# Second-phase block pipeline: layer-norm statistics batched over four blocks, with the Pool and Activation stage offsets shifted to match

A Trainium2 kernel in raw Bass, reviewed for correctness before it was run.

## The reference

~~~python
import numpy as np
import jax
import jax.numpy as jnp
def _softmax(x, axis=-1):
    return jax.nn.softmax(x, axis=axis)
def _gelu(x):
    return jax.nn.gelu(x, approximate=True)
def _silu(x):
    return jax.nn.silu(x)
def _sigmoid(x):
    return jax.nn.sigmoid(x)
def _layernorm(x, axis=-1, eps=1e-05):
    m = jnp.mean(x, axis=axis, keepdims=True)
    v = jnp.var(x, axis=axis, keepdims=True)
    return (x - m) / jnp.sqrt(v + eps)
def _scatter_add(tgt, idx, src, axis=0):
    return tgt.at[idx].add(src)
def _segment_sum(src, seg, n):
    return jax.ops.segment_sum(src, seg, n)
kernel_name = 'mk_seq_postln_d1_jaxref_r8_eb6085'
def setup_inputs(seed: int=0):
    np.random.seed(seed)
    _w = jnp.asarray
    def _L0_attn_setup():
        import jax, jax.numpy as jnp
        import numpy as np
        MAX_DIST = 8
        GUIDANCE_WEIGHT = 0.4
        EPS_MAG = 1e-06
        EPS_COS = 1e-08
        EPS_WSUM = 1e-08
        key = jax.random.key(seed)
        k1, k2 = jax.random.split(key)
        embeddings = jax.random.normal(k1, (4, 256, 128), dtype=jnp.float32)
        guidance_trajectories = jax.random.normal(k2, (64, 128), dtype=jnp.float32)
        return {'embeddings': embeddings, 'guidance_trajectories': guidance_trajectories}
    _L0_attn_in = _L0_attn_setup()
    def _L0_ffn_setup():
        import jax, jax.numpy as jnp
        import numpy as np
        B, S, D, F, E = (4, 256, 128, 512, 8)
        LN_EPS = 1e-05
        key = jax.random.key(seed)
        ks = jax.random.split(key, 6)
        sc = 0.02
        return {'x': jax.random.normal(ks[0], (B, S, D), dtype=jnp.float32), 'Wr': jax.random.normal(ks[1], (D, E), dtype=jnp.float32) * sc, 'br': jnp.zeros((E,), jnp.float32), 'ln_g': jnp.ones((D,), jnp.float32), 'ln_b': jnp.zeros((D,), jnp.float32), 'W1': jax.random.normal(ks[2], (E, D, F), dtype=jnp.float32) * sc, 'b1': jnp.zeros((E, F), jnp.float32), 'W2': jax.random.normal(ks[3], (E, F, D), dtype=jnp.float32) * sc, 'b2': jnp.zeros((E, D), jnp.float32)}
    _L0_ffn_in = _L0_ffn_setup()
    _d = {'L0_attn_embeddings': _L0_attn_in['embeddings'], 'L0_attn_guidance_trajectories': _L0_attn_in['guidance_trajectories'], 'L0_ffn_Wr': _L0_ffn_in['Wr'], 'L0_ffn_br': _L0_ffn_in['br'], 'L0_ffn_ln_g': _L0_ffn_in['ln_g'], 'L0_ffn_ln_b': _L0_ffn_in['ln_b'], 'L0_ffn_W1': _L0_ffn_in['W1'], 'L0_ffn_b1': _L0_ffn_in['b1'], 'L0_ffn_W2': _L0_ffn_in['W2'], 'L0_ffn_b2': _L0_ffn_in['b2']}
    _x0 = _d['L0_attn_embeddings']
    _d['L0_attn_embeddings'] = jax.random.normal(jax.random.fold_in(jax.random.key(seed), 1), (16, 256, 128), dtype=_x0.dtype)
    del _x0
    return _d
def reference(L0_attn_embeddings, L0_attn_guidance_trajectories, L0_ffn_Wr, L0_ffn_br, L0_ffn_ln_g, L0_ffn_ln_b, L0_ffn_W1, L0_ffn_b1, L0_ffn_W2, L0_ffn_b2):
    def _L0_attn_ref(embeddings, guidance_trajectories):
        import jax, jax.numpy as jnp
        import numpy as np
        MAX_DIST = 8
        GUIDANCE_WEIGHT = 0.4
        EPS_MAG = 1e-06
        EPS_COS = 1e-08
        EPS_WSUM = 1e-08
        B, S, D = embeddings.shape
        W = min(MAX_DIST, S - 1)
        diffs = embeddings[:, 1:, :] - embeddings[:, :-1, :]
        pos = jnp.arange(S)[:, None]
        k = jnp.arange(W)[None, :]
        idx = pos - W + k
        valid = (idx >= 0) & (pos >= 1)
        windows = diffs[:, jnp.clip(idx, 0, S - 2), :]
        w = jnp.minimum(pos, W)
        j = k - (W - w)
        lin = jnp.where(w > 1, 0.1 + 0.9 * j / jnp.maximum(w - 1, 1), 0.1)
        pos_weights = jnp.where(valid, lin, 0.0).astype(embeddings.dtype)
        mag = jnp.linalg.norm(windows, axis=-1, keepdims=True)
        is_valid_mag = mag > EPS_MAG
        normed = jnp.where(is_valid_mag, windows / jnp.where(is_valid_mag, mag, 1.0), 0.0)
        mag_weights = jnp.tanh(mag * 2.0)
        combined = pos_weights[None, :, :, None] * mag_weights
        g_norm = jnp.linalg.norm(guidance_trajectories, axis=-1)
        a_norm = jnp.linalg.norm(normed, axis=-1)
        dots = jnp.einsum('bswd,gd->bswg', normed, guidance_trajectories)
        sims = dots / (jnp.maximum(a_norm, EPS_COS)[..., None] * jnp.maximum(g_norm, EPS_COS))
        g_weights = jax.nn.softmax(sims * 2.0, axis=-1)
        influence = jnp.einsum('bswg,gd->bswd', g_weights, guidance_trajectories)
        blended = (1.0 - GUIDANCE_WEIGHT) * normed + GUIDANCE_WEIGHT * influence
        weight_sum = jnp.maximum(combined.sum(axis=2), EPS_WSUM)
        trajectories = (blended * combined).sum(axis=2) / weight_sum
        return trajectories
    def _L0_ffn_ref(x, Wr, br, ln_g, ln_b, W1, b1, W2, b2):
        import jax, jax.numpy as jnp
        import numpy as np
        B, S, D, F, E = (4, 256, 128, 512, 8)
        LN_EPS = 1e-05
        tokens_shape = x.shape[:-1]
        xt = x.reshape(-1, x.shape[-1])
        router_logits = xt @ Wr + br
        router_probs = jax.nn.softmax(router_logits, axis=-1)
        gates = jnp.max(router_probs, axis=-1, keepdims=True)
        idx = jnp.argmax(router_probs, axis=-1)
        onehot = jax.nn.one_hot(idx, E, dtype=xt.dtype)
        mu = jnp.mean(xt, axis=-1, keepdims=True)
        var = jnp.mean(jnp.square(xt - mu), axis=-1, keepdims=True)
        xn = (xt - mu) * jax.lax.rsqrt(var + LN_EPS) * ln_g + ln_b
        h = jnp.einsum('te,td,edf->tf', onehot, xn, W1) + b1[idx]
        h = jax.nn.relu(h)
        y = jnp.einsum('te,tf,efd->td', onehot, h, W2) + b2[idx]
        y = y * gates
        return y.reshape(tokens_shape + (y.shape[-1],))
    x = L0_attn_embeddings
    x = _layernorm(x + _L0_attn_ref(x, L0_attn_guidance_trajectories), axis=-1)
    x = _layernorm(x + _L0_ffn_ref(x, L0_ffn_Wr, L0_ffn_br, L0_ffn_ln_g, L0_ffn_ln_b, L0_ffn_W1, L0_ffn_b1, L0_ffn_W2, L0_ffn_b2), axis=-1)
    return x
_drawn_inputs = setup_inputs
def setup_inputs(seed=0):
    import zlib
    import numpy as np
    out = dict(_drawn_inputs(seed))
    spreads = {'L0_ffn_br': (0.0, 0.376),
     'L0_ffn_ln_g': (1.0, 0.6),
     'L0_ffn_ln_b': (0.0, 0.8),
     'L0_ffn_b1': (0.0, 0.8),
     'L0_ffn_b2': (0.0, 0.463)}
    factors = {'L0_ffn_Wr': 2.717, 'L0_ffn_W1': 4.831, 'L0_ffn_W2': 3.854}
    for name, (base, spread) in spreads.items():
        noise = np.random.default_rng([zlib.crc32(name.encode()), seed]).standard_normal(out[name].shape)
        drawn = base * np.exp(spread * noise) if base else spread * noise
        out[name] = jnp.asarray(drawn.astype(out[name].dtype))
    for name, factor in factors.items():
        out[name] = (out[name] * factor).astype(out[name].dtype)
    return out
~~~

## The kernel before

This version passed the check below.

Parts that the change does not touch are left out, as marked.

~~~python
from contextlib import ExitStack
import numpy as np
import concourse.bass as bass
from concourse import mybir
F32 = mybir.dt.float32
F16 = mybir.dt.float16
BF16 = mybir.dt.bfloat16
I32 = mybir.dt.int32
ALU = mybir.AluOpType
ACT = mybir.ActivationFunctionType
AX = mybir.AxisListType
P = 128
B, S, D = 16, 256, 128
T = B * S
E, FF = 8, 512
FC = FF // P
G = 64
W = 8
NT = 4
NU = T // (NT * P)
REG = T + P
PADROW = E * REG
NB = (T + E * (P - 1)) // P
ROW = D + 4
UN = 8
GR = 2
NB1, U1 = 16, 6
NB2 = NB - NB1
READ_1, TABLE_1, READ_2, TABLE_2 = 1, 8, 9, 18
LN_EPS = 1e-5
EPS_MAG, EPS_COS, EPS_WSUM, GUIDE = 1e-6, 1e-8, 1e-8, 0.4
POW2_MASK = 0x7F800000
ROOT_MAGIC = 0x5F3759DF
C_BAND = 0
C_ID = C_BAND + 4 * P
C_LT = C_ID + P
C_REG = C_LT + P
C_REV = C_REG + E
C_BLK = C_REV + E
C_TOK = C_BLK + NB
C_EID = C_TOK + NU * NT
C_N = C_EID + 1
def constants():
    c = np.zeros((P, C_N), np.float32)
    for s in range(1, S):
        w = min(s, W)
        for j in range(w):
            i = s - w + j
            v = np.float32(0.1) + np.float32(0.9) * np.float32(j) / np.float32(max(w - 1, 1)) if w > 1 else 0.1
            c[i // 2, C_BAND + (2 * (i % 2) + s % 2) * P + s // 2] = v
    c[:, C_ID:C_ID + P] = np.eye(P)
    c[:, C_LT:C_LT + P] = np.triu(np.ones((P, P)), 1)
    c[:, C_REG:C_REG + E] = np.arange(E) * REG
    c[:, C_REV:C_REV + E] = E - np.arange(E)
    c[:, C_BLK:C_BLK + NB] = np.arange(NB)
    p = np.arange(P)
    for u in range(NU):
        for k in range(NT):
            c[:, C_TOK + u * NT + k] = (2 * u + k // 2) * S + 2 * p + k % 2
    c[:, C_EID] = np.where((p % 32 < E) & (p < 96), p % 32, -1)
    return c
def build(nc, x, guide, wr, br, ln_g, ln_b, w1, b1, w2, b2, cst, rows, out):
    with ExitStack() as ctx:
        def sb(name, shape, dt=F32):
            return ctx.enter_context(nc.sbuf_tensor(name, shape, dt))
        def sem(name):
            return ctx.enter_context(nc.semaphore(name))
        bank = [ctx.enter_context(nc.psum_tensor(f"bank{i}", [P, 512], F32)) for i in range(8)]
        C = sb("C", [P, C_N])
        lt16 = sb("lt16", [P, P], BF16)
        ones16 = sb("ones16", [P, P], BF16)
        ones = sb("ones", [P, P])
        gd = sb("gd", [G, D])
        gdn = sb("gdn", [G, D])
        gdT = sb("gdT", [P, G])
        gdz = sb("gdz", [G, D + 1])
        gst = sb("gst", [G, 4])
        epsc = sb("epsc", [P, 1])
        tiny = sb("tiny", [P, 1])
        warm = sb("warm", [P, 2])
        Wr = sb("Wr", [P, E])
        brb = sb("brb", [P, E])
        gb = sb("gb", [P, 2])
        gbs = sb("gbs", [P, 2])
        W1 = sb("W1", [P, E, FF])
        W2 = sb("W2", [P, E, FC, D])
        W1h = sb("W1h", [P, E, FF], F16)
        W1l = sb("W1l", [P, E, FF], F16)
        W2hl = sb("W2hl", [P, E, FC, 2 * D], F16)
        bias = sb("bias", [96, FF + D])
        bias_r = sb("bias_r", [96, FF + D])
        bias_m = sb("bias_m", [96, FF + D], BF16)
        bias3 = sb("bias3", [96, FF + D], BF16)
        sums = sb("sums", [P, 16])
        most = sb("most", [P, 2])
        junk = sb("junk", [P, 2 * FF], BF16)
        norms = sb("norms", [P, 8])
        roots = sb("roots", [P, 12])
        scl = sb("scl", [P, 16])
        X = sb("X", [P, B, 2, D])
        XN = sb("XN", [P, B, D])
        Dd = [sb(f"Dd{i}", [P, 2, 2, D]) for i in range(3)]
        sq = sb("sq", [P, NT, D])
        N = [sb(f"N{i}", [P, NT, D]) for i in range(2)]
        V = [sb(f"V{i}", [P, NT, D + 1]) for i in range(3)]
        nT = sb("nT", [P, NT * P])
        ET = [sb(f"ET{i}", [G, NT * P]) for i in range(2)]
        sumsq_in = [sb(f"sumsq_in{i}", [P, NT]) for i in range(2)]
        guarded = sb("guarded", [P, NT])
        rmag = [sb(f"rmag{i}", [P, NT]) for i in range(2)]
        vars_ = [sb(f"vars{i}", [P, 2, NT]) for i in range(2)]
        rstd = [sb(f"rstd{i}", [P, 2, NT]) for i in range(2)]
        both = sb("both", [P, NT])
        half = sb("minus_half", [P, NT])
        square = sb("square", [P, 2, NT])
        guess = sb("guess", [P, 2, NT])
        st = [sb(f"st{i}", [P, 12, NT]) for i in range(3)]
        Y = [sb(f"Y{i}", [P, NT, D]) for i in range(2)]
        bn = sb("bn", [P, NT, 6])
        mv = [sb(f"mv{i}", [P, NT, 2]) for i in range(2)]
        R = [sb(f"R{i}", [P, NT, ROW]) for i in range(NU)]
        xT = sb("xT", [P, NT * P])
        lg = sb("lg", [P, NT, E])
        ex = sb("ex", [P, NT, E])
        oh = sb("oh", [P, NT, E])
        oh16 = sb("oh16", [P, NT, E], BF16)
        carry = sb("carry", [P, E])
        carry16 = sb("carry16", [P, E], BF16)
        rt = sb("rt", [P, 4, NT])
        place = [sb(f"place{i}", [P, NT], I32) for i in range(NU)]
        full = sb("full", [P, E])
# ... lines 132 to 149 left out
        XR = [sb(f"XR{i}", [P, ROW]) for i in range(UN)]
# ... lines 151 to 160 left out
        bn2 = [sb(f"bn2{i}", [P, 6]) for i in range(UN)]
        mv2 = [sb(f"mv2{i}", [P, GR, 2]) for i in range(UN // GR)]
        sd = [sb(f"sd{i}", [P, 3, GR]) for i in range(UN // GR)]
        OUT = [sb(f"OUT{i}", [P, D]) for i in range(UN)]
        ld = {n: sem("ld_" + n) for n in ("cst", "guide", "small", "x0", "x1", "x2", "x3", "w1", "w2", "bias", "gb")}
# ... lines 166 to 172 left out
        padded = sem("padded")
        every = {n: sem("every_" + n) for n in "token xs xh xl hl z xT_ps xt h_ps hh y_ps z0 bn mv sd rec shift out".split()}
        seen = sem("seen")
        row_loaded = [sem(f"row_loaded{i}") for i in range(UN)]
# ... lines 177 to 188 left out
        MAG, INV, CN, MT, Q, ZI, WI, SS, RV, VP, WR = range(11)
        def after(eng, signal, count):
            if not isinstance(count, int) or count > 0:
                eng.wait_ge(signal, count)
        def steps(stages):
            hi = max(lead for lead, _ in stages)
            lo = min(lead for lead, _ in stages)
# ... lines 196 to 201 left out
        def members(count, k):
            n = count(0) * UN + k
            return n % GR + 1 if n % GR == GR - 1 or n == NB - 1 else 0
        def group(count, k):
            return (count(0) * UN + k) // GR + 1
        def pads(eng, first, n):
            at = [eng.alloc_register(f"pad_row{first + e}") for e in range(n)]
# ... lines 209 to 213 left out
        def _(sp):
# ... lines 215 to 243 left out
            sp.wait_ge(s["tabled"], TABLE_1)
            for i in range(U1 // 2):
                sp.wait_ge(scattered[i], 16 * NT * 2)
            held_row = [sp.alloc_register(f"row{i}") for i in range(2 * UN)]
            row = {}
            def load_rows(first):
                n, half = min(UN, NB - first), first // UN % 2 * UN
                sp.load(held_row[half:half + n], blk_row[0:1, first:first + n])
                for j in range(n):
                    row[first + j] = sp.snap(held_row[half + j], min_val=0, max_val=PADROW)
            def load(count, k):
                after(sp, every["z0"], blocks(count(-1), k))
                after(sp, every["token"], blocks(count(-1), k))
                sp.dma_start(XR[k][:, :], rows[bass.ds(row[count(0) * UN + k], P), :]).then_inc(row_loaded[k], 16)
            load_rows(0)
            load_rows(UN)
            for b in range(NB):
                if b == UN:
                    sp.wait_ge(s["tabled"], READ_2)
                    pads(sp, 0, E // 2)
                    pads(sp, E // 2, E // 2)
                if b == NB1:
                    sp.wait_ge(s["tabled"], TABLE_2)
                    sp.wait_ge(padded, 16 * (E + 1))
                    sp.wait_ge(scattered[3], 16 * NT * 2)
                    load_rows(NB1)
                if b > NB1 and b % UN == UN // 2 and b + UN // 2 < NB:
                    load_rows(b + UN // 2)
                load(lambda d, turn=b // UN: turn + d, b % UN)
            for k in range(UN):
                sp.wait_ge(stored[k], 16 * (NB // UN + (k < NB % UN)))
        @block.gpsimd
        def _(pool):
            pool.memset(bias[:, :], 0.0)
            pool.memset(carry[:, :], 0.0)
            pool.memset(carry16[:, :], 0.0)
            pool.memset(padt[:, :], 0.0)
            pool.memset(sums[:, :], 0.0)
            pool.memset(used_end[:, 0:1], 0.0)
            pool.memset(first[:, E:E + 1], float(PADROW))
            pool.memset(epsc[:, :], LN_EPS)
            pool.memset(tiny[:, :], 1e-36)
            pool.memset(half[:, :], -0.5)
            for i in range(NU):
                pool.memset(R[i][:, :, D + 3:D + 4], 0.0)
            pool.memset(ones[:, :], 1.0)
            pool.memset(ones16[:, :], 1.0)
            pool.memset(gdz[:, D:D + 1], 1.0).then_inc(s["zeroed"], 1)
            pool.wait_ge(s["zeroed"], 1)
            pool.memset(padt[:, D + 2:D + 3].bitcast(I32), T).then_inc(s["pads_ready"], 1)
            def mag_roots(u):
                pool.wait_ge(s["sumsq"], u + 1)
                if u >= 2:
                    pool.wait_ge(s["mags"], u - 1)
                pool.tensor_tensor(rmag[u % 2][:, :], guarded[:, :], half[:, :], ALU.pow).then_inc(s["rmag"], 1)
            def std_roots(u):
                pool.wait_ge(s["vars"], u + 1)
                pool.tensor_tensor(rstd[u % 2][:, :, :], vars_[u % 2][:, :, :], half[:, :].unsqueeze(1).to_broadcast([P, 2, NT]), ALU.pow).then_inc(s["rstd"], 1)
            def tokens():
                for u in range(NU):
                    a = pool.tensor_copy(R[u][:, :, D + 2].bitcast(I32), C[:, C_TOK + u * NT:C_TOK + (u + 1) * NT])
                a.then_inc(s["tokens"], 1)
            def weight_roots():
                pool.wait_ge(s["roots_in"], 1)
                pool.tensor_tensor(roots[:, 0:4], norms[:, 0:4], half[:, :], ALU.pow).then_inc(s["roots"], 1)
            def scatter(u):
                pool.wait_ge(s["placed"], u + 1)
                pool.wait_ge(s["x1"], u + 1)
                pool.wait_ge(s["both"], 2 * u + 2)
                if u == 0:
                    pool.wait_ge(s["tokens"], 1)
                for k in range(NT):
                    pool.indirect_dma_start(
                        out=rows[:, :], out_offset=bass.IndirectOffsetOnAxis(ap=place[u][:, k:k + 1], axis=0),
                        in_=R[u][:, k, :], in_offset=None).then_inc(scattered[u // 2], 16)
            pool.wait_ge(s["guide_sq"], 1)
            pool.tensor_scalar(gst[:, 1:2], gst[:, 0:1], EPS_COS ** 2, None, ALU.max).then_inc(s["guide_sq"], 1)
            pool.wait_ge(s["guide_sq"], 2)
            pool.tensor_tensor(gst[:, 2:3], gst[:, 1:2], half[0:G, 0:1], ALU.pow).then_inc(s["guide_norm"], 1)
            pool.wait_ge(ld["cst"], 16)
            for i in range(-1, NU + 4):
                if i + 1 < NU:
                    mag_roots(i + 1)
                if i == 1:
                    tokens()
                if 2 <= i < NU:
                    std_roots(i - 2)
                if i == 5:
                    weight_roots()
                if i >= 4:
                    scatter(i - 4)
            def token(count, k):
                pool.wait_ge(row_loaded[k], count(1) * 16)
                pool.nop().then_inc(seen, 1)
                after(pool, stored[k], count(0) * 16)
                pool.nop().then_inc(seen, 1)
                pool.tensor_scalar(cg[k][:, :], XR[k][:, D:D + 1], scl[:, 3:4], None, ALU.mult)
                pool.tensor_copy(tok[k][:, :], XR[k][:, D + 2:D + 3].bitcast(I32)).then_inc(every["token"], 1)
            def store(count, k):
                pool.wait_ge(every["token"], blocks(count(0), k))
                pool.wait_ge(every["out"], blocks(count(0), k))
                pool.nop().then_inc(seen, 1)
                pool.indirect_dma_start(
                    out=out[:, :], out_offset=bass.IndirectOffsetOnAxis(ap=tok[k][:, 0:1], axis=0),
                    in_=OUT[k][:, :], in_offset=None, bounds_check=T - 1, oob_is_err=False).then_inc(stored[k], 16)
            steps([(-4, store), (3, token)])
        @block.tensor
        def _(pe):
            def spin(ps, n):
                for _ in range(n):
                    pe.matmul(ps, ones16[:, :], ones16[:, :].unsqueeze(1).to_broadcast([P, 4, P]), start=True, stop=True)
            pe.wait_ge(s["guided"], 1)
            pe.wait_ge(ld["cst"], 16)
            pe.transpose(log_ps[:, 128:128 + G], gdn[:, :], ident[0:G, 0:G]).then_inc(s["guideT_ps"], 1)
            def infl(u):
                pe.wait_ge(s["ET"], u + 1)
                if u >= 1:
                    pe.wait_ge(s["V"], u)
                if u == 4:
                    pe.wait_ge(s["sums"], 5)
                    pe.wait_ge(s["gains"], 1)
                    pe.matmul(sums_ps, ones[:, :], sums[:, :], start=True, stop=True).then_inc(s["sums_ps"], 1)
                for k in range(NT):
                    m = pe.matmul(tile_of(infl_ps, k), ET[u % 2][:, k * P:(k + 1) * P], gdz[:, :], start=True, stop=True)
                m.then_inc(s["infl_ps"], 1)
            def xT_(u):
                pe.wait_ge(s["x1"], u + 1)
                if u >= 1:
                    pe.wait_ge(s["xT_sb"], u)
                for k in range(NT):
                    m = pe.transpose(xT_ps[:, k * P:(k + 1) * P], R[u][:, k, 0:D], ident)
                m.then_inc(s["xT_ps"], 1)
            def nT_(u):
                if u >= 1:
                    pe.wait_ge(s["nT_sb"], u)
                    spin(nT_ps[:, :], 1)
                pe.wait_ge(s["n"], u + 1)
                for k in range(NT):
                    m = pe.transpose(nT_ps[:, k * P:(k + 1) * P], N[u % 2][:, k, :], ident)
                m.then_inc(s["nT_ps"], 1)
            def traj(u):
                if u >= 1:
                    pe.wait_ge(s["nT_sb"], min(u + 2, NU))
                    spin(nT_ps[:, :], 3)
                    pe.wait_ge(s["y"], u)
                pe.wait_ge(s["V"], u + 1)
                for k in range(NT):
                    for a in range(2):
                        m = pe.matmul(tile_of(traj_ps, k), band[a][k % 2], V[u % 3][:, 2 * (k // 2) + a, :],
                                      start=a == 0, stop=a == 1)
                m.then_inc(s["traj_ps"], 1)
            def logits(u):
                pe.wait_ge(s["xT_sb"], u + 1)
                if u == 0:
                    pe.wait_ge(s["guideT"], 1)
                    pe.wait_ge(ld["small"], 32)
                if u >= 1:
                    pe.wait_ge(s["shifted"], u)
                if u >= 1:
                    pe.wait_ge(s["slots"], u)
                if u == U1:
                    pe.wait_ge(s["counted"], U1)
                    pe.matmul(log_ps[:, 300:300 + E], ones16[:, :], carry16[:, :], start=True, stop=True).then_inc(s["tot_ps"], 1)
                pe.wait_ge(s["nT_sb"], min(u + 4, NU))
                for k in range(NT):
                    if k in (0, 2) and u < NU - 2:
                        spin(nT_ps[:, :], 1)
                    m = pe.matmul(log_ps[:, k * E:(k + 1) * E], xT[:, k * P:(k + 1) * P], Wr[:, :], start=True, stop=True)
                m.then_inc(s["logits_ps"], 1)
            def sims(u):
                pe.wait_ge(s["nT_sb"], u + 1)
                if u == 0:
                    pe.wait_ge(s["guideT"], 1)
                if u >= 1:
                    pe.wait_ge(s["ET"], u)
                pe.matmul(sims_ps[0:G, :], gdT[:, :], nT[:, :], start=True, stop=True).then_inc(s["sims_ps"], 1)
            def rank(u):
                pe.wait_ge(s["onehot"], u + 1)
                if u >= 1:
                    pe.wait_ge(s["counted"], u)
                pe.matmul(rank_ps, lt16[:, :], oh16[:, :, :], start=True, stop=False)
                pe.matmul(rank_ps, ones16[:, :], carry16[:, :].unsqueeze(1).to_broadcast([P, NT, E]), start=False, stop=False)
                for k in range(1, NT):
                    m = pe.matmul(rank_ps[:, k * E:], ones16[:, :], oh16[:, 0:NT - k, :], start=False, stop=k == NT - 1)
                m.then_inc(s["rank_ps"], 1)
            for i in range(0, NU + 4):
                if i == NU:
                    pe.wait_ge(s["nT_sb"], NU)
                if i < NU:
                    nT_(i)
                if i >= 4:
                    rank(i - 4)
                if 3 <= i <= NU + 2:
                    xT_(i - 3)
                if i < NU:
                    sims(i)
                elif i < NU + 3:
                    spin(nT_ps[:, :], 0)
                if 3 <= i <= NU + 2:
                    logits(i - 3)
                if 1 <= i <= NU:
                    traj(i - 1)
                if i < NU:
                    infl(i)
                elif i < NU + 3:
                    spin(nT_ps[:, :], 0)
            spin(nT_ps[:, :], 5)
            pe.wait_ge(s["counted"], NU)
            pe.matmul(log_ps[:, 300:300 + E], ones16[:, :], carry16[:, :], start=True, stop=True).then_inc(s["tot_ps"], 1)
            pe.wait_ge(s["tabled"], READ_2)
            def b_xT(count, k):
# ... lines 455 to 484 left out
            def b_y(count, k):
# ... lines 486 to 496 left out
                m.then_inc(every["y_ps"], 1)
            steps([(1, b_h), (4, b_xT), (0, b_next), (0, b_y)])
        @block.scalar
        def _(act):
# ... lines 501 to 526 left out
            def et(u):
                act.wait_ge(s["sims_ps"], u + 1)
                if u >= 2:
                    act.wait_ge(s["infl_ps"], u - 1)
                act.activation(ET[u % 2][:, :], sims_ps[0:G, :], ACT.Exp, scale=2.0).then_inc(s["ET"], 1)
            def x1(u):
                act.wait_ge(s["x1c"], u + 1)
                for k in range(NT):
                    a = act.activation(R[u][:, k, 0:D], Y[u % 2][:, k, :], ACT.Identity,
                                       scale=rstd[u % 2][:, 0, k:k + 1], bias=st[u % 3][:, WR, k:k + 1])
                a.then_inc(s["x1"], 1)
            def xT_(u):
                act.wait_ge(s["xT_ps"], u + 1)
                if u >= 1:
                    act.wait_ge(s["logits_ps"], u)
                act.activation(xT[:, :], xT_ps[:, :], ACT.Identity).then_inc(s["xT_sb"], 1)
            def rexp(u):
                act.wait_ge(s["shifted"], u + 1)
                act.activation(ex[:, :, :], lg[:, :, :], ACT.Exp).then_inc(s["exped"], 1)
            def squares(w, q):
                if q == 0:
                    act.wait_ge(ld["w1" if w is W1 else "w2"], 16)
                act.activation(junk[:, :], w[:, 2 * q:2 * q + 2], ACT.Square, accum_out=sums[:, (8 if w is W1 else 4) + q:(9 if w is W1 else 5) + q])
                act.drain()
                if q % 2:
                    act.nop().then_inc(s["sums"], 1)
            def squares_bias():
                act.wait_ge(ld["bias"], 96)
                act.wait_ge(ld["gb"], 32)
                act.activation(junk[0:96, 0:FF], bias[:, 0:FF], ACT.Square, accum_out=sums[0:96, 12:13])
                act.drain()
                act.nop().then_inc(s["sums"], 1)
                act.activation(sums[:, 13:15], gb[:, :], ACT.Square).then_inc(s["sums"], 1)
            def weights_hi(q):
                act.wait_ge(s["scaling"], 6)
                e = 2 * q
                act.activation(W1h[:, e:e + 2, :], W1[:, e:e + 2, :], ACT.Identity, scale=scl[:, 1:2])
                act.activation(W2hl[:, e:e + 2, :, 0:D], W2[:, e:e + 2, :, :], ACT.Identity,
                               scale=scl[:, 2:3]).then_inc(s["split_hi"], 1)
            for i in range(-1, NU + 3):
                if i + 1 < 4:
                    sumsq(i + 1)
                if 0 <= i < NU:
                    nT_(i)
                if 3 <= i <= NU + 2:
                    xT_(i - 3)
                if 3 <= i and i + 1 < NU:
                    sumsq(i + 1)
                if i in (NU - 1, NU):
                    weights_hi(i - NU + 1)
                if i == 0:
                    tanh(1)
                if 1 <= i < 3:
                    squares(W1, 2 * i - 2)
                    squares(W1, 2 * i - 1)
                if 0 <= i < NU:
                    et(i)
                if i == 3:
                    squares_bias()
                    squares(W2, 0)
                if i == 4:
                    squares(W2, 1)
                if 0 <= i < NU:
                    np_(i)
                if i != 0 and i + 1 < NU:
                    tanh(i + 1)
                if i == NU + 2:
                    weights_hi(3)
                if i >= 3:
                    rexp(i - 3)
                if 2 <= i <= NU + 1:
                    x1(i - 2)
                if i == NU + 1:
                    weights_hi(2)
                if i == 7:
                    act.wait_ge(s["scales_w"], 1)
                    act.activation(bias3[:, :], bias[:, :], ACT.Identity).then_inc(s["bias_hi"], 1)
                if i == 8:
                    act.wait_ge(s["bias_rest"], 1)
                    act.activation(bias_m[:, :], bias_r[:, :], ACT.Identity)
                    act.activation(bias3[32:64, :], bias_r[32:64, :], ACT.Identity).then_inc(s["bias_hi"], 1)
            act.activation(warm[:, 1:2], epsc[:, :], ACT.Sqrt)
            def b_xs(count, k):
                act.wait_ge(row_loaded[k], count(1) * 16)
                act.activation(xs[k][:, :], XR[k][:, 0:D], ACT.Identity, scale=XR[k][:, D + 1:D + 2]).then_inc(every["xs"], 1)
            def b_xt(count, k):
                act.wait_ge(every["xT_ps"], blocks(count(0), k))
                act.activation(xt[k][:, :], bank[7 * (k % 2)][:, 0:P], ACT.Identity, scale=gbs[:, 0:1], bias=gbs[:, 1:2]).then_inc(every["xt"], 1)
            def b_xh(count, k):
                act.wait_ge(every["xt"], blocks(count(0), k))
                act.activation(xh[k][:, :], xt[k][:, :], ACT.Identity).then_inc(every["xh"], 1)
            def b_hh(count, k):
                act.wait_ge(every["token"], blocks(count(0), k))
                act.wait_ge(every["h_ps"], blocks(count(0), k))
                act.activation(hh[k][:, :], bank[1 + k % 4][:, :], ACT.Relu).then_inc(every["hh"], 1)
            def b_sd(count, k):
                n = members(count, k)
                if n:
                    act.wait_ge(every["mv"], blocks(count(0), k))
                    act.activation(sd[k // GR][:, 0, 0:n], mv2[k // GR][:, 0:n, 1], ACT.Sqrt, bias=epsc[:, 0:1]).then_inc(every["sd"], 1)
            def b_fin(count, k):
                after(act, stored[k], count(0) * 16)
                act.wait_ge(every["shift"], group(count, k))
                scale, shift = (sd[k // GR][:, row, k % GR:k % GR + 1] for row in (1, 2))
                act.activation(OUT[k][:, :], z[k][:, :], ACT.Identity, scale=scale, bias=shift).then_inc(every["out"], 1)
            steps([(5, b_xs), (1, b_hh), (-4, b_fin), (4, b_xt), (-2, b_sd), (4, b_xh)])
        @block.vector
        def _(dve):
            tt, ts, stt = dve.tensor_tensor, dve.tensor_scalar, dve.scalar_tensor_tensor
            dve.wait_ge(ld["guide"], 16)
            dve.wait_ge(s["zeroed"], 1)
            tt(gdn[:, :], gd[:, :], gd[:, :], ALU.mult)
            ts(gdz[:, 0:D], gd[:, :], GUIDE, None, ALU.mult)
            dve.drain()
            dve.tensor_reduce(gst[:, 0:1], gdn[:, :], AX.X, ALU.add).then_inc(s["guide_sq"], 1)
            def guide():
                dve.wait_ge(s["guide_norm"], 1)
                ts(gdn[:, :], gd[:, :], gst[:, 2:3], None, ALU.mult).then_inc(s["guided"], 1)
                dve.wait_ge(ld["cst"], 16)
                dve.tensor_copy(lt16[:, :], C[:, C_LT:C_LT + P])
                dve.wait_ge(s["guideT_ps"], 1)
                dve.tensor_copy(gdT[:, :], log_ps[:, 128:128 + G]).then_inc(s["guideT"], 1)
            def diff(u, part):
                b = slice(2 * u, 2 * u + 2)
                if part == 0:
                    g = [0, 1, 1, 2, 2, 3, 3, 3][u]
                    dve.wait_ge(ld[f"x{g}"], 32 if g < 3 else 64)
                    if u >= 3:
                        dve.wait_ge(s["np"], u - 2)
                    tt(Dd[u % 3][:, :, 0, :], X[:, b, 1, :], X[:, b, 0, :], ALU.subtract)
                else:
                    tt(Dd[u % 3][:, :, 1, :], XN[:, b, :], X[:, b, 1, :], ALU.subtract).then_inc(s["diff"], 1)
            def window(i):
                f, v, y, r, g = i + 1, i - 1, i - 2, i - 3, i - 4
                do_f, do_d = 0 <= f < NU, 0 <= i + 2 < NU
                do_v, do_y, do_r, do_g = 0 <= v < NU, 0 <= y < NU, 0 <= r < NU, 0 <= g < NU
                sf, sv, sy = st[f % 3], st[v % 3], st[y % 3]
                by_expert = lambda a: a.unsqueeze(1).to_broadcast([P, NT, E])
                by_tile = lambda a: a.unsqueeze(2).to_broadcast([P, NT, E])
                def influence(k):
                    a = stt(V[v % 3][:, k, 0:D], tile_of(infl_ps, k)[:, 0:D], sv[:, Q, k:k + 1], V[v % 3][:, k, 0:D], ALU.mult, ALU.add)
                    if k == NT - 1:
                        a.then_inc(s["V"], 1)
                def weight_sums():
                    dve.wait_ge(s["infl_ps"], v + 1)
                    for h in range(2):
                        a = dve.reciprocal(sv[:, ZI, 2 * h:2 * h + 2].unsqueeze(2), pair(infl_ps[h])[:, :, D:D + 1])
                    a.then_inc(s["zi"], 1)
                def quotients():
                    dve.wait_ge(s["zi"], v + 1)
                    tt(sv[:, Q, :], sv[:, ZI, :], sv[:, MT, :], ALU.mult).then_inc(s["q"], 1)
                def influences():
                    quotients()
                    dve.wait_ge(s["q"], v + 1)
                    dve.wait_ge(s["np"], v + 1)
                    for k in range(NT):
                        influence(k)
                def root(*range_):
                    x = vars_[y % 2][:, :, :]
                    for n in range(*range_):
                        if n == 0:
                            dve.wait_ge(s["vars"], y + 1)
                            ts(guess[:, :, :].bitcast(I32), x.bitcast(I32), -0.5, float(ROOT_MAGIC), ALU.mult, ALU.add).then_inc(s["rooting"], 1)
                        else:
                            dve.wait_ge(s["rooting"], 10 * (i - NU) + n)
                            if n % 3 == 1:
                                a = tt(square[:, :, :], guess[:, :, :], guess[:, :, :], ALU.mult)
                            elif n % 3 == 2:
                                a = stt(square[:, :, :], square[:, :, :], -0.5, x, ALU.mult, ALU.mult)
                            else:
                                a = stt(guess[:, :, :] if n < 9 else rstd[y % 2][:, :, :], square[:, :, :], 1.5, guess[:, :, :], ALU.add, ALU.mult)
                            a.then_inc(s["rooting"], 1)
                def trajectory(k):
                    a = stt(Y[y % 2][:, k, :], tile_of(traj_ps, k)[:, 0:D], sy[:, SS, k:k + 1], X[:, 2 * y + k // 2, k % 2, :], ALU.mult, ALU.add)
                    if k % 2:
                        a.then_inc(s["y_half" if k == 1 else "y"], 1)
                def direction(k):
                    a = ts(N[f % 2][:, k, :], Dd[f % 3][:, k // 2, k % 2, :], sf[:, INV, k:k + 1], None, ALU.mult)
                    if k == NT - 1:
                        a.then_inc(s["n"], 1)
                if i == NU:
                    weight_sums()
                    influences()
                if do_y:
                    dve.wait_ge(s["traj_ps"], y + 1)
                    for h in range(2):
                        a = ts(sy[:, WI, 2 * h:2 * h + 2].unsqueeze(2), pair(traj_ps[h])[:, :, D:D + 1], EPS_WSUM, None, ALU.max)
                    a.then_inc(s["wsum"], 1)
                if do_v and i < NU:
                    weight_sums()
                if i == 5:
                    scales(0)
                if i == 6:
                    scales(4)
                if do_g:
                    dve.wait_ge(s["onehot"], g + 1)
                    dve.tensor_reduce(cnt[:, :], oh[:, :, :].rearrange("p k e -> p e k"), AX.X, ALU.add).then_inc(s["counts"], 1)
                    dve.wait_ge(s["exped"], g + 1)
                    dve.tensor_reduce(rt[:, 2, :], ex[:, :, :], AX.X, ALU.add).then_inc(s["esum"], 1)
                if do_y:
                    dve.wait_ge(s["wsum"], y + 1)
                    dve.reciprocal(sy[:, SS, :], sy[:, WI, :]).then_inc(s["ss"], 1)
                if do_v and i < NU:
                    quotients()
                if do_g:
                    dve.wait_ge(s["counts"], g + 1)
                    tt(carry[:, :], carry[:, :], cnt[:, :], ALU.add).then_inc(s["carried"], 1)
                    dve.wait_ge(s["esum"], g + 1)
                    dve.reciprocal(R[g][:, :, D], rt[:, 2, :])
                if i == 5:
                    scales(1)
# ... lines 738 to 1086 left out
            def b_mv(count, k):
                dve.wait_ge(every["bn"], blocks(count(0), k))
                dve.bn_aggr(mv2[k // GR][:, k % GR, :], bn2[k][:, :]).then_inc(every["mv"], 1)
            def b_rec(count, k):
                n = members(count, k)
                if n:
                    dve.wait_ge(every["sd"], group(count, k))
                    dve.reciprocal(sd[k // GR][:, 1, 0:n], sd[k // GR][:, 0, 0:n]).then_inc(every["rec"], 1)
            def b_shift(count, k):
                n = members(count, k)
                if n:
                    dve.wait_ge(every["rec"], group(count, k))
                    stt(sd[k // GR][:, 2, 0:n], mv2[k // GR][:, 0:n, 0], -1.0, sd[k // GR][:, 1, 0:n], ALU.mult, ALU.mult).then_inc(every["shift"], 1)
            steps([(1, b_hl), (-1, b_mv), (0, b_z0), (-2, b_rec), (0, b_z), (-2, b_shift), (0, b_bn), (0, b_table), (4, b_xl), (4, b_split)])
def kernel(**inputs):
    import concourse.bacc as bacc
# ... lines 1103 to 1107 left out
    for name in names:
        a = np.ascontiguousarray(inputs["L0_" + name])
        arrays["in_" + name] = a
        aps.append(nc.dram_tensor("in_" + name, a.shape, mybir.dt.from_np(a.dtype), kind="ExternalInput").ap())
    arrays["in_constants"] = constants()
    aps.append(nc.dram_tensor("in_constants", (P, C_N), F32, kind="ExternalInput").ap())
    rows = nc.dram_tensor("rows", (PADROW + P, ROW), F32, kind="Internal").ap()
    out = nc.dram_tensor("out", (T, D), F32, kind="ExternalOutput").ap()
# ... lines 1116 to 1119 left out
~~~

## The change

The second phase finishes each group of blocks with one square root, one reciprocal and one shift over the group's statistics. Raising `GR` from 2 to 4 halves the number of these small instructions on the Activation and Vector engines. A group's scale and shift now exist later relative to its first block, so the final normalisation and the indirect store move from four to six steps behind. The token stage moves from three steps ahead to one, which keeps it seven steps ahead of the store within the eight-slot rotation.

~~~diff
--- before.py
+++ after.py
@@ -22,9 +22,9 @@
 PADROW = E * REG
 NB = (T + E * (P - 1)) // P
 ROW = D + 4
 UN = 8
-GR = 2
+GR = 4
 NB1, U1 = 16, 6
 NB2 = NB - NB1
 READ_1, TABLE_1, READ_2, TABLE_2 = 1, 8, 9, 18
 LN_EPS = 1e-5
@@ -345,9 +345,9 @@
                 pool.nop().then_inc(seen, 1)
                 pool.indirect_dma_start(
                     out=out[:, :], out_offset=bass.IndirectOffsetOnAxis(ap=tok[k][:, 0:1], axis=0),
                     in_=OUT[k][:, :], in_offset=None, bounds_check=T - 1, oob_is_err=False).then_inc(stored[k], 16)
-            steps([(-4, store), (3, token)])
+            steps([(-6, store), (1, token)])
         @block.tensor
         def _(pe):
             def spin(ps, n):
                 for _ in range(n):
@@ -628,9 +628,9 @@
                 after(act, stored[k], count(0) * 16)
                 act.wait_ge(every["shift"], group(count, k))
                 scale, shift = (sd[k // GR][:, row, k % GR:k % GR + 1] for row in (1, 2))
                 act.activation(OUT[k][:, :], z[k][:, :], ACT.Identity, scale=scale, bias=shift).then_inc(every["out"], 1)
-            steps([(5, b_xs), (1, b_hh), (-4, b_fin), (4, b_xt), (-2, b_sd), (4, b_xh)])
+            steps([(5, b_xs), (1, b_hh), (-6, b_fin), (4, b_xt), (-2, b_sd), (4, b_xh)])
         @block.vector
         def _(dve):
             tt, ts, stt = dve.tensor_tensor, dve.tensor_scalar, dve.scalar_tensor_tensor
             dve.wait_ge(ld["guide"], 16)
~~~

## The check

The check is the build for the chip, then a run in the instruction-level simulator with its race detector on. The run must end, and the outputs must be finite and agree with the reference within bounds. The ways it can end:

A. it passes
B. a data race: two accesses to the same memory (SBUF, PSUM or DRAM) that nothing orders, a PSUM bank conflict among them
C. a semaphore race: a wait that different increments can meet, or an increment or clear that is not ordered with a wait and can change what the wait sees
D. deadlock or hang: instructions wait on each other for ever, whether the build finds the cycle, the simulator stops, or the run times out
E. NaN or inf turns up in an output or on the way
F. wrong values: finite, but they differ from the reference by more than the check allows
G. a read of memory that was never written or still holds another tile's data, or an access out of bounds
H. the build refuses the kernel: no space, an operand or instruction that the hardware rules do not allow, or a check of the builder such as low-precision accumulation
I. the chip stops the program with an error

## The review, before the run

The left-out lines are inferred. `steps` is read as walking a trip index i and calling each stage, in listed order, on block i + lead. `blocks(count(0), k)` is read as block + 1, which `store`'s wait on its own `every["out"]` requires. NB = 5112 // 128 = 39 and UN = 8.

**Group arithmetic: safe.** `members` is non-zero at n = 3, 7, ..., 35 (value 4) and at n = 38 (value 3). That gives ten increments each of `sd`, `rec` and `shift`. `group` asks for n // 4 + 1, at most 10.

**Statistics slots: safe.** `mv2` and `sd` now have two slots, with shapes that follow `GR`.
- Group j's `mv2` slot is rewritten by `b_mv(4j+8)` on Vector trip 4j+9. Its readers are `b_sd`, whose semaphore Vector waits on in `b_rec`, and `b_shift` on trip 4j+5.
- Group j's `sd` rows are last read by `b_fin(4j+3)` on Activation trip 4j+9. They are rewritten only after `b_sd` of group j+2, on trip 4j+13, which `b_rec` waits for.

**Group readiness against `b_fin`: safe.** Block 4j is finished on Activation trip 4j+6. Its group's `b_sd` is on trip 4j+5, and Vector's `b_rec` and `b_shift` are on Vector trip 4j+5. A lead of -6 is late enough.

**OUT and tok reuse: safe.** `b_fin` and `token` both wait on `stored[k]`. `token(b)` on Pool trip b-1 needs `store(b-8)`, issued on trip b-2.

**XR and cg reuse: safe.** `load` waits for `z0` and `token` of block b-8. `token` writes `cg[k]` only after `row_loaded` and, by its wait on `stored[k]`, after `b_z` of block b-8.

**Pool against Activation: the place that deserves the least trust.** `b_hh` has `act.wait_ge(every["token"], blocks(count(0), k))`, so block b's Relu needs `token(b)`.

On Pool, `steps([(-6, store), (1, token)])` puts `store(b-7)` directly before `token(b)` on trip b-1. Pool issues in order, and `store` blocks on `pool.wait_ge(every["out"], blocks(count(0), k))`. So `token(b)` needs `b_fin(b-7)`.

On Activation, the list is `(5, b_xs), (1, b_hh), (-6, b_fin), ...`. `b_hh(b)` runs on trip b-1, and `b_fin(b-7)` also runs on trip b-1, after it.

With the first real numbers, on trip 6:
- Activation reaches `b_hh(7)` and waits for `token` >= 8. `b_fin(0)` is the next stage in the same queue.
- Pool has done tokens 0 to 6, so the semaphore stands at 7. It now meets `store(0)`, which waits for `out` >= 1. `token(7)` is queued behind it.
- `out` is still 0, because only `b_fin` increments it.

Each engine waits for an instruction that stands behind the other's wait. No other engine increments `token` or `out`. Vector then stops at `b_hl(7)`, which needs `hh(7)`. The shift for group 0 is ready by then and cannot help.

The old leads did not close this cycle. `token(b)` still followed `store(b-7)`, but on Pool trip b-3. `b_fin(b-7)` was on Activation trip b-3, two trips before `b_hh(b)`. Keeping the store-to-token distance at seven preserved the slot reuse, but the slack against `b_hh` went from two trips to less than none.

An escape would be a `steps` that sorts stages by lead, so that `b_fin` precedes `b_hh`. The deliberately interleaved Vector list, with leads 1, -1, 0, -2, 0, -2, argues against that.

**Races before that point: none found.** `z(b+8)` on Vector follows `hh(b+8)`, which follows `b_fin(b)` in Activation order. Fewer and smaller statistics tiles cannot exhaust SBUF. The numerics are the same per column.

Chances: A 3%, B 1%, C 1%, D 93%, E 0%, F 1%, G 0.5%, H 0.5%, I 0%.

Forecast: D.

## The result

The version deadlocked.

~~~text
DeadlockException: Deadlock detected!
simulate(): machine quiescent with 11 timeline(s) still parked — deadlock:
  core 0 I-258: parked on SemWait { wait: SyncWait { sync_type: semaphore, id: 201, ant_name: Some("every_z0"), wait_mode: sem_ge_imm, wait_value: Some(7), wait_reg: None }, receive_overhead_ns: 0 }
  core 0 I-5373: parked on SemWait { wait: SyncWait { sync_type: semaphore, id: 190, ant_name: Some("every_token"), wait_mode: sem_ge_imm, wait_value: Some(8), wait_reg: None }, receive_overhead_ns: 4 }
  core 0 I-6721: parked on SemWait { wait: SyncWait { sync_type: semaphore, id: 199, ant_name: Some("every_hh"), wait_mode: sem_ge_imm, wait_value: Some(8), wait_reg: None }, receive_overhead_ns: 7 }
  core 0 I-6723: parked on DeviceAcquire { device: Engine { engine: DVE, component: WAIT_STAGE }, role: OTHER, parts: DeviceParts { mask: 65535, mode: 0 } }
  core 0 I-6725: parked on DeviceAcquire { device: Engine { engine: DVE, component: WAIT_STAGE }, role: OTHER, parts: DeviceParts { mask: 65535, mode: 0 } }
  core 0 I-6727: parked on DeviceAcquire { device: Engine { engine: DVE, component: WAIT_STAGE }, role: OTHER, parts: DeviceParts { mask: 65535, mode: 0 } }
  core 0 I-6729: parked on DeviceAcquire { device: Engine { engine: DVE, component: WAIT_STAGE }, role: OTHER, parts: DeviceParts { mask: 65535, mode: 0 } }
  core 0 I-6731: parked on DeviceAcquire { device: Engine { engine: DVE, component: WAIT_STAGE }, role: OTHER, parts: DeviceParts { mask: 65535, mode: 0 } }
  core 0 I-6733: parked on DeviceAcquire { device: Engine { engine: DVE, component: WAIT_STAGE }, role: OTHER, parts: DeviceParts { mask: 65535, mode: 0 } }
  core 0 I-724: parked on SemWait { wait: SyncWait { sync_type: semaphore, id: 207, ant_name: Some("every_out"), wait_mode: sem_ge_imm, wait_value: Some(1), wait_reg: None }, receive_overhead_ns: 8 }
  core 0 I-7308: parked on SemWait { wait: SyncWait { sync_type: semaphore, id: 194, ant_name: Some("every_hl"), wait_mode: sem_ge_imm, wait_value: Some(8), wait_reg: None }, receive_overhead_ns: 12 }
  Core 0: ACT waits for PL, PL waits for ACT.
  Core 0: ACT is stuck at I-5373 (EventSemaphore, just before kernel.py:621): every_token (Sem190) is 7 and must be >= 8. PL I-732 (TensorCopy, kernel.py:341) would add 1, but comes 6 instructions after I-724, where PL is stuck; 31 more instructions would add to it.
[cut]
~~~

## The repair

A later version passed the same check. Against the failing version:

~~~diff
--- before.py
+++ after.py
@@ -340,19 +340,19 @@
                 pool.tensor_scalar(cg[k][:, :], XR[k][:, D:D + 1], scl[:, 3:4], None, ALU.mult)
                 pool.tensor_copy(tok[k][:, :], XR[k][:, D + 2:D + 3].bitcast(I32)).then_inc(every["token"], 1)
             def store(count, k):
                 pool.wait_ge(every["token"], blocks(count(0), k))
                 pool.wait_ge(every["out"], blocks(count(0), k))
                 pool.nop().then_inc(seen, 1)
                 pool.indirect_dma_start(
                     out=out[:, :], out_offset=bass.IndirectOffsetOnAxis(ap=tok[k][:, 0:1], axis=0),
                     in_=OUT[k][:, :], in_offset=None, bounds_check=T - 1, oob_is_err=False).then_inc(stored[k], 16)
-            steps([(-6, store), (1, token)])
+            steps([(1, token), (-6, store)])
         @block.tensor
         def _(pe):
             def spin(ps, n):
                 for _ in range(n):
                     pe.matmul(ps, ones16[:, :], ones16[:, :].unsqueeze(1).to_broadcast([P, 4, P]), start=True, stop=True)
             pe.wait_ge(s["guided"], 1)
             pe.wait_ge(ld["cst"], 16)
             pe.transpose(log_ps[:, 128:128 + G], gdn[:, :], ident[0:G, 0:G]).then_inc(s["guideT_ps"], 1)
             def infl(u):
~~~

## Why

The fault is an ordering cycle between two in-order engines, Pool and Activation. The two lines that make it are Pool's `steps([(-6, store), (1, token)])` and Activation's `steps([(5, b_xs), (1, b_hh), (-6, b_fin), ...])`. Most of the body of `steps` is left out. It is read here as running each stage, in listed order, on block i + lead of trip i.

Place the instructions in code order first:

- On Pool, trip 6 runs `store` for block 0, then `token` for block 7.
- On Activation, trip 6 runs `b_hh` for block 7, then `b_fin` for block 0.

Now the waits:

- `store` of block 0 holds `pool.wait_ge(every["out"], blocks(count(0), k))`, with target 1. In the printed code only `b_fin` raises `out`, and block 0's `b_fin` stands behind `b_hh` of block 7.
- `b_hh` of block 7 holds `act.wait_ge(every["token"], blocks(count(0), k))`, with target 8. Pool has done tokens 0 to 6, so the count is 7. The eighth increment stands behind `store` of block 0.

The tool shows this. ACT is stuck where "every_token (Sem190) is 7 and must be >= 8". The Pool TensorCopy that would add 1 "comes 6 instructions after I-724, where PL is stuck". I-724 waits for `every_out` at 1. The "31 more instructions" fit 39 blocks: 7 done, one named, 31 left.

The other parked engines follow from this. A wait for `every_hh` at 8 is Vector's `b_hl` for block 7, which trip 6 runs before its `b_z0` for block 6. That `b_z0` is the seventh, which fits the wait for `every_z0` at 7: it is SP's load of block 14. The wait for `every_hl` at 8 is downstream too.

The earlier leads were safe. With `(-4, store), (3, token)`, `token(b)` followed `store(b-7)` on Pool trip b-3. With `b_fin` at -4, `b_fin(b-7)` ran on Activation trip b-3, two trips before `b_hh(b)`. The new leads put all four stages on trip b-1, in crossed order.

`GR = 4` is not itself in the cycle, but it is why `b_fin` moved. A group's `b_sd` runs on trip 4j+5, after `b_fin` in the list. So `b_fin` of block 4j cannot run before trip 4j+6, and a lead of -6 is the first that fits this list order.

The repair is one line, `steps([(1, token), (-6, store)])`. `token(b)` now runs before `store(b-7)` on trip b-1. It still needs `store(b-8)` through `after(pool, stored[k], count(0) * 16)`, and that store was issued on trip b-2. `store(b-8)` needs `b_fin(b-8)`, which is on Activation trip b-2, before `b_hh(b)` on trip b-1. Each of these dependencies now points to an earlier place, so this cycle is removed. No wait was dropped or weakened. `GR = 4` and both leads of -6 stayed, and that version passed the check.

Keeping store first and giving `token` a lead of 2 should also break the cycle by the same count. That was not run.

Two things are not settled by the output. The report is cut, so that `b_fin` sits behind I-5373 rests on the Activation list and the tool's "PL waits for ACT", not on a printed instruction number. The runs also do not show whether the larger group is faster.

## On a chip

It should hang on a chip as well: the engines run their own in-order streams, and neither wait can ever be met, whatever the timing. This rests on the code and on the Trainium skill's "Debugging Trainium Hangs", which names an unsatisfiable set of semaphore waits as a cause of kernel hangs; no chip run is shown.

## The review in hindsight

The review was right in both letter and cause. Its "Fewer and smaller statistics tiles" was a slip without effect: `mv2` and `sd` have half as many tiles, each twice as large, so the total is the same. The deciding step was to list the two engines' stages for the same trip and put the first real numbers in: "Activation reaches `b_hh(7)` and waits for `token` >= 8", against "It now meets `store(0)`, which waits for `out` >= 1". The tool printed the same two waits, with `token` at 7. The prediction that Vector stops waiting for the eighth `hh` was also borne out.

Comparing with the old leads was useful too. It showed that the store-to-token distance of seven had been kept, while the distance from `b_fin` to `b_hh` had shrunk from two trips to none, with the wrong order inside the trip.

"No other engine increments `token` or `out`" was stated although parts of the kernel are left out. For `token`, the tool's count of remaining increments agrees with one per block. For `out`, the tool's "PL waits for ACT" agrees, but no count is printed. The order of stages inside a trip was an inference about `steps`, and the review said so and named a reading that would have escaped.

## What to carry to other kernels

When stage leads of a hand-scheduled pipeline change, recheck every pair of engines that wait on each other, not only the slot distance inside one engine. For each wait, write the trip and the position in the list of both the waiter and the increment, and look for crossed pairs, on the same trip or across trips, and for cycles through a third engine. A stage that feeds another engine should not queue behind a wait that this engine can meet only after it has received the feed; swapping the order inside one trip can be the whole difference.
